# A change to a kernel

A Trainium2 kernel in raw Bass. Each change is traced through the code before it is run; then its result is given, and at the end why.

## The inputs

The reference program's inputs, by name, type and shape:

~~~text
L0_attn_x: float32 [8, 512, 128]
L0_attn_alpha: float32 []
L0_attn_Wq: float32 [128, 128]
L0_attn_bq: float32 [128]
L0_attn_Wk: float32 [128, 128]
L0_attn_bk: float32 [128]
L0_attn_Wv: float32 [128, 128]
L0_attn_bv: float32 [128]
L0_attn_W_o: float32 [16, 8, 8]
L0_attn_Wfc: float32 [128, 128]
L0_attn_bfc: float32 [128]
L0_ffn_router_w: float32 [8, 128]
L0_ffn_expert_bias: float32 [8]
L0_ffn_w1: float32 [8, 256, 128]
L0_ffn_w3: float32 [8, 256, 128]
L0_ffn_w2: float32 [8, 128, 256]
L0_ffn_sw1: float32 [2, 256, 128]
L0_ffn_sw3: float32 [2, 256, 128]
L0_ffn_sw2: float32 [2, 128, 256]
L1_attn_Wq: float32 [128, 128]
L1_attn_Wk: float32 [128, 128]
L1_attn_Wv: float32 [128, 128]
L1_attn_Wo: float32 [128, 128]
L1_ffn_w_g: float32 [8, 128]
L1_ffn_c_fc: float32 [8, 128, 512]
L1_ffn_c_proj: float32 [8, 512, 128]
~~~

## The kernel

This version passes the check below. Parts that the changes do not touch are left out, as marked.

~~~python
from contextlib import ExitStack
import concourse.bass as bass
from concourse import mybir
ALU = mybir.AluOpType
ACT = mybir.ActivationFunctionType
AX = mybir.AxisListType
F32 = mybir.dt.float32
F32R = mybir.dt.float32r
BF16 = mybir.dt.bfloat16
I32 = mybir.dt.int32
P = 128
B, S, D = 8, 512, 128
TOK = B * S
TPC = S // P
TILES = TOK // P
H, HD = 16, 8
# ... lines 17 to 24 left out
WIN = 2 * P
HALO = 64
# ... lines 27 to 29 left out
def macaron(nc, x, alpha, w_qkv0, bias_rows0, wo0, wo0_t, wfc0, router0, expert_bias, up0, down0,
            w_qkv1, wo1, router1, up1, down1, out, stop_after=99):
    ctx = ExitStack()
    with ctx:
# ... lines 34 to 37 left out
        ps = ctx.enter_context(nc.psum_tensor("ps", [P, 8, 512], F32))
        X = sb("X", [P, TILES, D])
        XT = sb("XT", [P, TOK])
        dn1 = sb("dn1", [P, U1, HB1, D])
        ident = sb("ident", [P, P])
        ident_b = sb("ident_b", [P, P], BF16)
        before = sb("before", [P, P], BF16)
# ... lines 45 to 58 left out
        xn = sb("xn", [P, TPC, D])
        xT_c = sb("xT_c", [P, S])
        alpha_s = sb("alpha_s", [P, 1])
        col = sb("col", [P, 24])
        load = {k: sem(f"load_{k}") for k in ("x", "up0", "up1", "rest", "small", "dn1")}
# ... lines 64 to 73 left out
        for n in names:
            kinds = ["tr_done", "xt_copied", "lg_done", "lg_copied", "var_ready", "rstd_ready", "xn_ready"]
            if n == "F1b":
                kinds = []
            if n in ("P", "F0a", "F1a"):
                kinds = [k for k in kinds if k != "lg_copied" and (k != "lg_done" or n == "P")]
            if n == "P":
                kinds.append("split_done")
            if n[0] == "F":
                kinds += ["split_done", "up_done", "pre_done", "hi_done", "lo_done", "down_done", "y_copied", "y_back", "x_added"]
                kinds += ["prod_done", "weighed"] if n[1] == "0" else ["sq_done", "lo_pool"]
# ... lines 85 to 91 stand in the diff
                          "t_ready", "y_exp", "pvh_done"]
            sems[n] = {k: sem(f"{n}_{k}") for k in kinds}
        ENGINES = 4
# ... lines 95 to 103 left out
        def norm_stats_vector(eng, s, i, c):
# ... lines 105 to 111 left out
            eng.tensor_scalar(var_eps[:, :], mv[:, :, 1], EPS, None, ALU.add).then_inc(s["var_ready"], 1)
# ... lines 113 to 119 left out
        def norm_logits_vector(eng, s, i, c, lay, bank=7):
            eng.wait_ge(s["lg_done"], i + 1)
            lg = ps[:, bank, 0:TPC * E].rearrange("p (t e) -> p t e", e=E)
            dst = logits[:, bass.ds(TPC * c, TPC), :]
            eng.tensor_tensor(dst, lg, ebias[:, lay, :].unsqueeze(1).to_broadcast([P, TPC, E]),
                              ALU.add).then_inc(s["lg_copied"], 1)
# ... lines 126 to 128 left out
        def norm_turn_tensor(eng, s, i, bank=6):
# ... lines 130 to 134 left out
        def norm_logits_tensor(eng, s, i, lay, bank=7):
# ... lines 136 to 141 left out
        def norm_scalar(eng, s, i, c, lay, bank=6):
            eng.wait_ge(s["tr_done"], i + 2)
            if lay is not None:
                eng.wait_ge(s["lg_copied"], i + 1)
            eng.activation(xT_c[:, :], ps[:, bank, :], ACT.Copy).then_inc(s["xt_copied"], 1)
            eng.activation(XT[:, bass.ds(c * S, S)], ps[:, bank, :], ACT.Copy).then_inc(s["xt_copied"], 1)
# ... lines 148 to 179 left out
        def split_gpsimd(eng, s, XS, c, p):
            hi, lo = XS[:, p, 0, :], XS[:, p, 1, :]
# ... lines 182 to 184 left out
            eng.tensor_tensor(lo, xt, hi.bitcast(F32), ALU.subtract).then_inc(s["split_done"], 1)
        def ffn_tensor(eng, s, lay, XS, hl, yT, w_hi, w_lo, dn_hi, dn_lo, nxt):
            U, HB, G = ffn_shape(lay)
# ... lines 188 to 191 left out
            def up(c, p, done, j):
# ... lines 193 to 198 left out
                for g in range(G):
                    bank = (j * G + g) % 4
# ... lines 201 to 205 left out
            def down(c, p, done, j):
# ... lines 207 to 216 left out
                y, hi, lo = ps[:, 4 + p, :], hl[:, 0, j % slots, :], hl[:, 1, j % slots, :]
# ... lines 218 to 220 left out
            def turn_back(c, p):
# ... lines 222 to 249 left out
        def gated_scalar(eng, s, h, hl, yT, nxt):
            U, HB, G = ffn_shape(0)
# ... lines 252 to 286 left out
        def squared_scalar(eng, s, h, hl, yT, nxt):
            U, HB, G = ffn_shape(1)
# ... lines 289 to 324 left out
        def gated_vector(eng, s, h, hl, nxt):
            U, HB, G = ffn_shape(0)
# ... lines 327 to 350 left out
        def squared_vector(eng, s, h, hl, cwb, loads, nxt):
            U, HB, G = ffn_shape(1)
# ... lines 353 to 386 left out
        def gated_gpsimd(eng, s, XS, h, cwb, loads, nxt):
            U, HB, G = ffn_shape(0)
# ... lines 389 to 405 left out
        def squared_gpsimd(eng, s, XS, h, hl, nxt):
            U, HB, G = ffn_shape(1)
# ... lines 408 to 429 left out
        def gate_gpsimd(eng):
            eng.tensor_tensor(gated[:, :], half_neg[:, 0:1], half_neg[:, 0:1], ALU.mult)
            eng.drain()
# ... lines 433 to 550 left out
        OUT = 7
# ... lines 552 to 557 left out
        def tail_steps(s, lay, rows_of, on, oT, rden, bank=OUT):
            def turn_out_tensor(eng, n, t):
                eng.wait_ge(s["ot_copied"], TPC * n)
                eng.wait_ge(s["on_ready"], TPC * n + t)
                for g in range(4):
                    last = eng.transpose(ps[:, bank, g * P:(g + 1) * P], rows_of(t, g), ident[:, :])
                last.then_inc(s["on_tr"], 1)
            def divide_vector(eng, n, t):
                eng.wait_ge(s["on_tr"], TPC * n + t + 1)
                v = ps[:, bank, :].rearrange("p (h r) -> p h r", r=32)
                eng.reciprocal(rden, v[:, :, HD])
                eng.drain()
                eng.tensor_tensor(on[:, t, :].rearrange("p (h d) -> p h d", d=HD), v[:, :, 0:HD],
                                  rden.unsqueeze(2).to_broadcast([P, H, HD]), ALU.mult).then_inc(s["on_ready"], 1)
            def turn_back_tensor(eng, n):
                eng.wait_ge(s["on_ready"], TPC * (n + 1))
                for t in range(TPC):
                    last = eng.transpose(ps[:, bank, t * P:(t + 1) * P], on[:, t, :], ident[:, :])
                last.then_inc(s["oT_tr"], 1)
            def copy_back_scalar(eng, n):
                eng.wait_ge(s["oT_tr"], n)
                eng.activation(oT[:, :], ps[:, bank, :], ACT.Copy).then_inc(s["oT_ready"], 1)
            def project_out_tensor(eng, n):
                eng.wait_ge(s["oT_ready"], n)
                for t in range(TPC):
                    last = eng.matmul(ps[:, bank, t * P:(t + 1) * P], oT[:, t * P:(t + 1) * P], out_w[lay][:, :],
                                      start=True, stop=True)
                last.then_inc(s["o_done"], 1)
            def residual_vector(eng, n, chunk):
                eng.wait_ge(s["o_done"], n)
                x_c = tiles_of(chunk)
                eng.tensor_tensor(x_c, x_c, ps[:, bank, :].rearrange("p (t d) -> p t d", d=D),
                                  ALU.add).then_inc(s["x_added"], 1)
            return (turn_out_tensor, divide_vector, turn_back_tensor, copy_back_scalar, project_out_tensor,
                    residual_vector)
        r0 = ExitStack()
        bq_s, bk, bv, bfc = (sb(n, [P, D], F32, r0) for n in ("bq_s", "bk", "bv", "bfc"))
# ... lines 595 to 599 left out
        with ExitStack() as st:
# ... lines 601 to 609 left out
            def body(block):
                s = sems["P"]
                @block.sync
                def _(eng):
# ... lines 614 to 627 left out
                def _(eng):
# ... lines 629 to 652 left out
                def _(eng):
# ... lines 654 to 673 left out
                def _(eng):
# ... lines 675 to 684 left out
                def _(eng):
# ... lines 686 to 702 left out
                    eng.wait_ge(load["small"], 16 * (12 + H))
# ... lines 704 to 715 left out
        def ffn_phase(name, lay, nxt):
# ... lines 717 to 720 left out
            U, HB, G = ffn_shape(lay)
            number = ["F0a", "F0b", "F1a", "F1b"].index(name)
# ... lines 723 to 725 left out
            with ExitStack() as st:
                XS = sb(f"{name}_xs", [P, 2, 2, S], F32R, st)
# ... lines 728 to 742 left out
                def body(block):
# ... lines 744 to 746 left out
                    def _(eng):
                        if lay == 1:
                            eng.wait_ge(bar, ENGINES * b0)
                            eng.dma_start(w_raw, up1).then_inc(load["up1"], 16)
                            eng.dma_start(dn1[:, :, :, :], down1).then_inc(load["dn1"], 16)
                        weights_sync(eng, s, lay, cw_t, cwb, m0 + 3, number)
                    @block.tensor
                    def _(eng):
# ... lines 755 to 758 left out
                        eng.wait_ge(dn_split, number + 1)
# ... lines 760 to 762 left out
                    def _(eng):
                        if lay == 1:
                            eng.wait_ge(load["up1"], 16 * load_number)
                            eng.activation(w_top, w_raw, ACT.Copy).then_inc(up1_top, 1)
                            eng.wait_ge(load["dn1"], 16 * load_number)
                        eng.activation(dn_hi[:, :, :, :], dn_raw[:, :, :, :], ACT.Copy).then_inc(dn_top, 1)
# ... lines 769 to 776 left out
                    def _(eng):
# ... lines 778 to 784 left out
                    def _(eng):
# ... lines 786 to 789 left out
                        eng.wait_ge(dn_top, number + 1)
# ... lines 791 to 798 left out
        def window(t):
            lo, hi = max(0, t * P - HALO), min(S, t * P - HALO + WIN)
            return lo, hi, lo - (t * P - HALO), hi - (t * P - HALO)
        def attn0():
# ... lines 803 to 811 stand in the diff
            state["bar"] += 1
            state["step"] += 5
            with ExitStack() as st:
                def ab(n, shape, dt=F32):
# ... lines 816 to 851 stand in the diff
                    @block.gpsimd
                    def _(eng):
# ... lines 854 to 862 stand in the diff
                            return a[:, :, :, k * HD:(k + 1) * HD].rearrange("p t h r -> p (t h) r")
                        def rows_q(k, p):
                            q3 = qs[:, 0].rearrange("p t (h d) -> p (t h) d", d=HD)
# ... lines 866 to 872 left out
                        def rows_k(k):
                            k3 = qs[:, 1].rearrange("p t (h d) -> p (t h) d", d=HD)
                            gate_gpsimd(eng)
                            eng.tensor_copy(three(KA, 0), k3)
                            eng.tensor_copy(three(KA, 2), k3)
# ... lines 878 to 908 stand in the diff
                        barrier(eng, b0)
                    @block.scalar
                    def _(eng):
# ... lines 912 to 914 left out
                        eng.wait_ge(step, n0 + 3)
                        eng.activation(col[:, 22:23], ps[:, 0, 0:1], ACT.Exp, scale=-1.0).then_inc(step, 1)
                        def input_scalar(chunk):
# ... lines 918 to 956 stand in the diff
                                    take_turned(number, KT[:, (g + 1) % 4, :])
                                if n % 4 == 1:
                                    take_turned(number, QT[:, (g + 1) % 2, :])
                                if n % 4 == 2:
                                    if first and g == 0:
# ... lines 962 to 993 stand in the diff
                    @block.vector
                    def _(eng):
                        norm_credits_vector(eng, s, nxt)
# ... lines 997 to 1009 left out
                        eng.tensor_tensor(col[:, 18:19], col[:, 20:21], col[:, 8:9], ALU.mult)
                        eng.tensor_scalar(col[:, 21:22], col[:, 16:17], col[:, 19:20], 1.0 / (B * D), ALU.mult, ALU.mult)
                        eng.drain()
# ... lines 1013 to 1018 stand in the diff
                        eng.scalar_tensor_tensor(out=dist[:, 1, :], in0=dist[:, 0, :], scalar=-1.0, in1=dist[:, 0, :],
                                                 op0=ALU.mult, op1=ALU.max)
                        eng.drain()
# ... lines 1022 to 1034 left out
                        def take_q(k):
                            eng.wait_ge(s["pj_done"], 3 * k + 1)
                            if not (isinstance(k, int) and k == 0):
                                eng.wait_ge(s["asm_done"], 2 * k - 1)
                            eng.scalar_tensor_tensor(out=qs[:, 0],
# ... lines 1040 to 1042 left out
                                                     op0=ALU.mult, op1=ALU.add).then_inc(s["qs_ready"], 1)
                        def take_k(k):
                            eng.wait_ge(s["pj_done"], 3 * k + 2)
                            if not (isinstance(k, int) and k == 0):
                                eng.wait_ge(s["asm_done"], 2 * k)
# ... lines 1048 to 1067 stand in the diff
                            for n in range(UNITS):
                                maxima(c, p, n)
                                if n == 0:
# ... lines 1071 to 1086 stand in the diff
                        norm_apply_vector(eng, s, B, B - 2)
# ... lines 1088 to 1094 stand in the diff
                        norm_logits_vector(eng, s, B + 1, B - 1, nxt, SPARE)
                        barrier(eng, b0)
                    @block.tensor
                    def _(eng):
                        norm_credits_tensor(eng, s)
                        eng.sem_inc(s["on_tr"], TPC)
                        eng.wait_ge(step, n0 + 2)
                        eng.matmul(ps[:, 0, 0:1], ones_f[:, :], col[:, 20:21], start=True, stop=True).then_inc(step, 1)
                        def project(part):
                            for t in range(TPC):
                                last = eng.matmul(ps[:, SPARE, t * P:(t + 1) * P], xa[:, t * P:(t + 1) * P],
                                                  qkv_w[lay][:, part * D:(part + 1) * D], start=True, stop=True)
                            last.then_inc(s["pj_done"], 1)
                        def turn(number, src, g):
                            eng.wait_ge(s["taken"], number)
                            for t in range(TPC):
                                last = eng.transpose(
                                    ps[:, TURN, t * P:(t + 1) * P],
                                    src[:, t, 4 * g:4 * g + 4, :].rearrange("p h r -> p (h r)").bitcast(F32),
# ... lines 1114 to 1180 stand in the diff
                                    if first and g == 0:
# ... lines 1182 to 1193 stand in the diff
                                        eng.wait_ge(s["asm_done"], 2 * (c + 2))
                                    turn(number, KA, (g + 1) % 4)
                                if n % 4 == 1:
                                    turn(number, QA[:, p if g < 3 else 1 - p], (g + 1) % 4)
                                if n % 4 == 2:
                                    if g > 0:
                                        eng.wait_ge(s["m_ready"], c * HALVES + 8 * g)
                                        turn(number, QA[:, p], g - 1)
                                    elif not first:
                                        eng.wait_ge(s["m_ready"], c * HALVES)
                                        turn(number, QA[:, 1 - p], 3)
                                    else:
                                        eng.wait_ge(s["taken"], number)
                                        eng.sem_inc(s["qk_tr"], 1)
                                u = n - BEHIND
                                if u >= 0:
# ... lines 1210 to 1255 stand in the diff
                            turn_out(eng, B, t)
                        turn_back(eng, B)
                        project_out(eng, B)
# ... lines 1259 to 1263 left out
        def attn1():
# ... lines 1265 to 1268 left out
            GR = H // 2
            UR, YR = 4, 6
            SETS = H // 4
            PAIRS = H // 2
# ... lines 1273 to 1276 left out
            VC = 16
            with ExitStack() as st:
                def ab(n, shape, dt=F32):
                    return sb(f"{name}_{n}", shape, dt, st)
                oT = ab("oT", [P, S])
                xa = ab("xa", [P, S])
                rden = ab("rden", [P, H])
                VA = ab("VA", [P, (TPC * H + 1) * VC])
                QT = ab("QT", [P, GR, S], F32R)
                KT = ab("KT", [P, GR, S], F32R)
                OT = ab("OT", [P, SETS, S])
                Um = ab("U", [P, UR, TPC, S])
                Y = ab("Y", [P, YR - 2, TPC, S])
# ... lines 1290 to 1293 left out
                TURN = 3
# ... lines 1295 to 1299 left out
                def y_two(m, h):
                    n = y_number(m, h)
                    two = Y[:, n:n + 2] if n < YR - 2 else y_more[:, 0:2]
# ... lines 1303 to 1307 left out
                QA = up1_hi[:, :, :].rearrange("p u n -> p (u n)").rearrange("p (h r) -> p h r", r=64)
                KA = up1_lo[:, :, :].rearrange("p u n -> p (u n)").rearrange("p (h r) -> p h r", r=64)
                on = xn
# ... lines 1311 to 1328 left out
                def load_rows_gpsimd(eng, c):
                    eng.wait_ge(s["k_done"], c + 1)
                    gate(eng)
                    eng.tensor_copy(xa[:, :], XT[:, bass.ds(((c + 1) % B) * S, S)]).then_inc(s["xa_ready"], 1)
                def load_values_gpsimd(eng, c, first):
# ... lines 1334 to 1336 left out
                    eng.tensor_copy(xT_c[:, :], XT[:, bass.ds(c * S, S)]).then_inc(s["xv_ready"], 1)
# ... lines 1338 to 1350 left out
                def take_k_vector(eng, k, bank):
# ... lines 1352 to 1358 left out
                    eng.scalar_tensor_tensor(out=KA[:, :, 8:16], in0=k3, scalar=-2.0, in1=KA[:, :, 0:8].bitcast(F32),
                                             op0=ALU.mult, op1=ALU.subtract).then_inc(s["k_taken"], 1)
# ... lines 1361 to 1419 left out
                    eng.tensor_copy((QT, KT)[i % 2][:, i // 2, :], ps[:, bank, :]).then_inc(s["turned"], 1)
# ... lines 1421 to 1469 left out
                    eng.tensor_copy(OT[:, g, :], ps[:, OUT, :]).then_inc(s["ot_copied"], 1)
# ... lines 1471 to 1631 left out
                        eng.sem_inc(s["on_tr"], TPC)
                        eng.sem_inc(s["pvh_done"], 1)
                        def outputs(c, m, pair, kts):
                            if kts[0] == 0:
                                eng.wait_ge(s["y_exp"], c * H + 2 * pair + 2)
                                if pair == 0:
                                    eng.wait_ge(s["v_taken"], c + 1)
                                if pair % 2 == 0:
                                    eng.wait_ge(s["ot_copied"], c * SETS + pair // 2)
                            for kt in kts:
                                for h in (2 * pair, 2 * pair + 1):
                                    j = 32 * (h % 4)
                                    v0 = (kt * H + h) * VC
                                    last = eng.matmul(ps[j:j + 32, OUT, :], VA[:, v0:v0 + 32], y_slot(m, h)[:, kt, :],
                                                      start=(kt == 0), stop=(kt == TPC - 1))
                            if kts[-1] == TPC - 1:
                                last.then_inc(s["pvh_done"], 1)
# ... lines 1649 to 1808 left out
    w1 = np.concatenate([a["L0_ffn_sw1"], a["L0_ffn_w1"]], 0)
# ... lines 1810 to 1839 left out
~~~

## The check

Each version is built for the chip and then run in the instruction-level simulator with its race detector on. The run must end, and the outputs must be finite and agree with the reference within bounds. A version can fail by a data race, a semaphore race, a deadlock, NaN or inf, wrong values, a read of memory that it has not written, or a refusal by the build. The simulator fills memory that was never written with NaN and refuses most reads of bytes that still belong to an earlier tile. The race detector takes semaphore waits and drains, with what follows from them, as order. Queue order serves between TensorE's matmuls and transposes, except in the row-tile case below; on another engine it does not order a compute instruction's write after an earlier compute instruction's read, whatever the distance. It also counts as data races, when nothing orders them, two engines on one PSUM bank and 32-partition quadrant, reads included; two matmuls from different row tiles of one tiling mode into one bank and quadrant; and two Pool instructions in which different Q7 cores both read or both write the same 16 partitions, the cores being counted from each operand's start partition. A wait on an engine's compute instruction covers its earlier compute instructions. Most reads of SBUF or PSUM bytes last written under another tensor's name are refused, padding included.

## Change 1, to the kernel above

~~~diff
--- before.py
+++ after.py
@@ -85,7 +85,7 @@
             if n[0] == "A":
                 kinds += ["asm_done", "qk_tr", "ot_copied", "on_tr", "on_ready", "oT_tr", "oT_ready", "o_done", "x_added"]
             if n == "A0":
-                kinds += ["xs_ready", "pj_done", "qs_ready", "v_taken", "va_ready", "taken", "sc_done", "half_begun", "m_ready", "s2_done", "exp_done", "pv_done"]
+                kinds += ["xs_ready", "pj_done", "qs_ready", "v_taken", "va_ready", "taken", "kz_ready", "sc_done", "half_begun", "m_ready", "s2_done", "exp_done", "pv_done"]
             if n == "A1":
                 kinds += ["q_done", "k_done", "v_done", "q_taken", "k_taken", "v_taken", "sums_ready", "sides_ready",
                           "recip_ready", "xa_ready", "xv_ready", "turned", "d_done", "g_done", "dp_vector", "u_ready", "s_ready",
@@ -803,9 +803,8 @@
             name, lay, nxt = "A0", 0, 0
             UNITS = 4 * TPC
             HALVES = 2 * UNITS
-            PAIRS = UNITS // 2
             TURNED = 3 * TPC
-            BEHIND, LAST = 7, 8
+            BEHIND, LAST = 8, 9
             TURN, OUT0, SPARE = 3, 6, 7
             s = sems[name]
             b0, n0 = state["bar"], state["step"]
@@ -816,36 +815,32 @@
                     return sb(f"{name}_{n}", shape, dt, st)
                 QA = ab("QA", [P, 2, TPC, H, 32], F32R)
                 KA = ab("KA", [P, TPC, H, 32], F32R)
-                VA = ab("VA", [P, 2, TPC, H, 32])
+                VA = ab("VA", [P, TPC, H, 32])
                 QT = ab("QT", [P, 2, S], F32R)
                 KT = ab("KT", [P, 4, S], F32R)
-                QM = ab("QM", [P, 2, S], F32R)
-                OT = ab("OT", [P, 2, 4, S])
+                KZ = ab("KZ", [P, 2, 4, S], F32R)
+                QZ = ab("QZ", [P, 2, 4, S], F32R)
+                OT = ab("OT", [P, 4, S])
                 rden = ab("rden", [P, H])
-                on = ab("on", [P, TPC, D])
-                oT = ab("oT", [P, S])
-                PT = dn1[:, :, :, :].rearrange("p u b d -> p (u b d)").rearrange("p (n j q) -> p n j q", n=2, j=4)
+                on, oT = xn, xT_c
+                PT = dn1[:, :, :, :].rearrange("p u b d -> p (u b d)").rearrange("p (n k b q) -> p n k b q", n=4, k=2, b=2)
                 xa = ab("xa", [P, S])
                 qs = ab("qs", [P, 2, TPC, D])
                 v_new = ab("v_new", [P, TPC, D])
-                OT_of = [OT[:, p] for p in range(2)]
-                tails = [tail_steps(s, lay, lambda t, g, p=p: OT_of[p][:, g, t * P:(t + 1) * P], on, oT, rden[:, :], SPARE)
-                         for p in range(2)]
-                dist = OT[:, 0, 0:2, :].rearrange("p a q -> p (a q)").rearrange("p (a w) -> p a w", w=WIN)
-                dist_i = OT[:, 0, 2, 0:WIN].bitcast(I32)
+                (turn_out, divide, turn_back, copy_back, project_out, residual) = tail_steps(
+                    s, lay, lambda t, g: OT[:, g, t * P:(t + 1) * P], on, oT, rden[:, :], SPARE)
+                dist = OT[:, 0:2, :].rearrange("p a q -> p (a q)").rearrange("p (a w) -> p a w", w=WIN)
+                dist_i = OT[:, 2, 0:WIN].bitcast(I32)
                 mask = ab("mask", [P, WIN])
+                own = ab("own", [P, 4])
                 mask_b = ab("mask_b", [P, 2 * WIN], BF16)
                 pad_ready = sem("A0_pad_ready")
                 def older(c):
                     return (c + (B - 2)) % B
                 def half_bank(h):
                     return h % 3
-                def half_of(h):
-                    return h // 8, (h % 8) // 4, h % 4
-                def span(m2):
-                    _, _, a, _ = window(2 * m2)
-                    _, _, _, b = window(2 * m2 + 1)
-                    return a, WIN + b
+                def two(bank, w0, w1):
+                    return ps[:, bank, :].rearrange("p (b w) -> p b w", b=2)[:, :, w0:w1]
                 def group_turn(n):
                     return (n // 4) * 3 + n % 4
                 def body(block):
@@ -854,9 +849,11 @@
                         eng.iota(dist_i, pattern=[[1, WIN]], base=-HALO, channel_multiplier=-1)
                         eng.memset(QA[:, :, :, :, :].rearrange("p c t h r -> p (c t h r)").bitcast(F32), 0.0)
                         eng.memset(KA[:, :, :, :].rearrange("p t h r -> p (t h r)").bitcast(F32), 0.0)
-                        eng.memset(VA[:, :, :, :, :].rearrange("p c t h r -> p (c t h r)"), 0.0)
+                        eng.memset(VA[:, :, :, :].rearrange("p t h r -> p (t h r)"), 0.0)
+                        for a in (QZ,):
+                            eng.memset(a[:, :, :, :].rearrange("p n j q -> p (n j q)").bitcast(F32), 0.0)
                         eng.drain()
-                        eng.memset(VA[:, :, :, :, HD:HD + 1].rearrange("p c t h r -> p (c t h) r"), 1.0)
+                        eng.memset(VA[:, :, :, HD:HD + 1], 1.0)
                         eng.memset(KA[:, :, :, 3 * HD:3 * HD + 1].bitcast(F32), 1.0)
                         eng.drain().then_inc(pad_ready, 1)
                         def three(a, k):
@@ -878,31 +875,43 @@
                             eng.drain()
                             eng.tensor_tensor(three(KA, 1), k3, three(KA, 0).bitcast(F32), ALU.subtract)
                             eng.drain().then_inc(s["asm_done"], 1)
-                        def values(k, p):
-                            eng.tensor_tensor(VA[:, p, :, :, 0:HD],
-                                              v_new[:, :, :].rearrange("p t (h d) -> p t h d", d=HD),
-                                              bv[:, :].rearrange("p (h d) -> p h d", d=HD).unsqueeze(1)
-                                              .to_broadcast([P, TPC, H, HD]), ALU.add).then_inc(s["va_ready"], 1)
+                        def spread(number, g):
+                            eng.wait_ge(s["taken"], number + 1)
+                            gate_gpsimd(eng)
+                            for j in range(4):
+                                last = eng.tensor_scalar(KZ[:, g % 2, j, :], KT[:, g, :].bitcast(F32), own[:, j:j + 1],
+                                                         None, ALU.mult)
+                            last.then_inc(s["kz_ready"], 1)
+                        def values(c, done, m):
+                            if done:
+                                eng.wait_ge(s["pv_done"], UNITS * (c - 1) + 13 + m)
+                            eng.tensor_tensor(VA[:, m, :, 0:HD], v_new[:, m, :].rearrange("p (h d) -> p h d", d=HD),
+                                              bv[:, :].rearrange("p (h d) -> p h d", d=HD),
+                                              ALU.add).then_inc(s["va_ready"], 1)
                         eng.wait_ge(s["qs_ready"], 1)
                         rows_q(0, 0)
                         eng.wait_ge(s["qs_ready"], 2)
                         rows_k(0)
-                        eng.wait_ge(s["v_taken"], 1)
-                        values(0, 0)
+                        spread(0, 0)
                         def chunk(c, p, done):
+                            turned = 2 + TURNED * c
+                            spread(turned, 1)
                             norm_gpsimd(eng, s, c)
                             x_c = tiles_of(c)
                             eng.tensor_tensor(x_c, x_c, bfc[:, :].unsqueeze(1).to_broadcast([P, TPC, D]), ALU.add)
+                            spread(turned + 3, 2)
+                            eng.wait_ge(s["v_taken"], c + 1)
+                            values(c, done, 0)
+                            values(c, done, 1)
                             eng.wait_ge(s["qs_ready"], 2 * (c + 1) + 1)
-                            eng.wait_ge(s["qk_tr"], 2 + TURNED * c + 3)
+                            eng.wait_ge(s["qk_tr"], turned + 3)
                             rows_q(c + 1, 1 - p)
+                            values(c, done, 2)
+                            values(c, done, 3)
+                            spread(turned + 6, 3)
                             eng.wait_ge(s["qs_ready"], 2 * (c + 2))
-                            eng.wait_ge(s["qk_tr"], 2 + TURNED * c + 7)
                             rows_k(c + 1)
-                            eng.wait_ge(s["v_taken"], c + 2)
-                            if done:
-                                eng.wait_ge(s["pv_done"], PAIRS * c)
-                            values(c + 1, 1 - p)
+                            spread(turned + 9, 0)
                         all_chunks(eng, chunk)
                         norm_gpsimd(eng, s, B)
                         norm_gpsimd(eng, s, B + 1)
@@ -918,39 +927,44 @@
                             eng.activation(xa[:, :], XT[:, bass.ds(chunk * S, S)], ACT.Copy).then_inc(s["xs_ready"], 1)
                         def take_v(k):
                             eng.wait_ge(s["pj_done"], 3 * (k + 1))
+                            if not (isinstance(k, int) and k == 0):
+                                eng.wait_ge(s["va_ready"], TPC * k)
                             eng.activation(v_new[:, :, :].rearrange("p t d -> p (t d)"), ps[:, SPARE, :],
                                            ACT.Copy).then_inc(s["v_taken"], 1)
                         def take_turned(number, dst):
                             eng.wait_ge(s["qk_tr"], number + 1)
                             eng.activation(dst, ps[:, TURN, :], ACT.Copy).then_inc(s["taken"], 1)
+                        def take_shifted(number, dst):
+                            eng.wait_ge(s["qk_tr"], number + 1)
+                            for j in range(4):
+                                r = 32 * j
+                                last = eng.activation(dst[r:r + 32, j, :], ps[r:r + 32, TURN, :], ACT.Copy)
+                            last.then_inc(s["taken"], 1)
                         def weights(c, u):
-                            n, pair = UNITS * c + u, PAIRS * c + u // 2
-                            m2 = u // 2 % 2
-                            a, b = span(m2)
+                            m, n = u % 4, UNITS * c + u
+                            _, _, w0, w1 = window(m)
                             for i in range(2):
                                 eng.wait_ge(s["s2_done"], 2 * n + i + 1)
-                                if not (isinstance(pair, int) and pair < 2):
-                                    eng.wait_ge(s["pv_done"], pair - 1)
-                                eng.activation(PT[:, m2, 2 * (u % 2) + i, a:b], ps[:, 4 + i, a:b],
+                                if not (isinstance(n, int) and n < 4):
+                                    eng.wait_ge(s["pv_done"], n - 3)
+                                eng.activation(PT[:, m, i, :, w0:w1], two(4 + i, w0, w1),
                                                ACT.Exp).then_inc(s["exp_done"], 1)
-                        def copy_out(c, p, g):
-                            eng.wait_ge(s["pv_done"], PAIRS * c + 2 * g + 2)
-                            eng.wait_ge(s["on_tr"], TPC * c)
-                            eng.activation(OT[:, p, g, :], ps[:, OUT0, :], ACT.Copy).then_inc(s["ot_copied"], 1)
-                        copy_back = tails[0][3]
+                        def copy_out(c, g):
+                            eng.wait_ge(s["pv_done"], UNITS * c + 4 * g + 4)
+                            eng.wait_ge(s["on_tr"], TPC * (c + 1))
+                            eng.activation(OT[:, g, :], ps[:, OUT0, :], ACT.Copy).then_inc(s["ot_copied"], 1)
                         input_scalar(0)
-                        take_v(0)
                         take_turned(0, KT[:, 0, :])
                         take_turned(1, QT[:, 0, :])
                         def chunk(c, p, done):
                             first = done == 0
                             for n in range(UNITS):
-                                if n % 4 == 3:
+                                if n % 4 == (LAST + 3) % 4:
                                     v = n - LAST
                                     if v >= 0:
-                                        copy_out(c, p, v // 4)
+                                        copy_out(c, v // 4)
                                     elif not first:
-                                        copy_out(c - 1, 1 - p, (v + UNITS) // 4)
+                                        copy_out(c - 1, (v + UNITS) // 4)
                                 g = n // 4
                                 number = 2 + TURNED * c + group_turn(n)
                                 if n % 4 == 0:
@@ -962,32 +976,32 @@
                                         eng.wait_ge(s["qk_tr"], number + 1)
                                         eng.sem_inc(s["taken"], 1)
                                     else:
-                                        take_turned(number, QM[:, (g + 3) % 2, :])
+                                        take_shifted(number, QZ[:, (g + 3) % 2])
                                 u = n - BEHIND
                                 if u >= 0:
                                     weights(c, u)
                                 elif not first:
                                     weights(c - 1, u + UNITS)
+                                if n == 1:
+                                    take_v(c)
                                 if n == 2:
-                                    norm_scalar(eng, s, c, older(c), nxt, SPARE)
-                                if n == 3:
                                     eng.wait_ge(s["pj_done"], 3 * (c + 1))
                                     input_scalar((c + 1) % B)
-                                if n == 7:
-                                    take_v(c + 1)
-                                if n == 12 and not first:
+                                if n == 3:
+                                    norm_scalar(eng, s, c, older(c), nxt, SPARE)
+                                if n == 13 and not first:
                                     copy_back(eng, c)
                         all_chunks(eng, chunk)
-                        for n in range(LAST + 1):
+                        for n in range(LAST):
+                            if n % 4 == (LAST + 3) % 4 and n < LAST - 1:
+                                copy_out(B - 1, (n - LAST + UNITS) // 4)
                             if n == 2:
-                                take_turned(2 + TURNED * B, QM[:, 1, :])
-                            if n == 3:
-                                copy_out(B - 1, 1, 2)
+                                take_shifted(2 + TURNED * B, QZ[:, 1])
                             if n < BEHIND:
                                 weights(B - 1, n + UNITS - BEHIND)
-                            if n == 2:
+                            if n == 3:
                                 norm_scalar(eng, s, B, B - 2, nxt, SPARE)
-                        copy_out(B - 1, 1, 3)
+                        copy_out(B - 1, 3)
                         copy_back(eng, B)
                         norm_scalar(eng, s, B + 1, B - 1, nxt, SPARE)
                         barrier(eng, b0)
@@ -1013,6 +1027,8 @@
                         eng.scalar_tensor_tensor(out=col[:, 20:21], in0=col[:, 18:19], scalar=ident[:, 0:1],
                                                  in1=col[:, 21:22], op0=ALU.mult, op1=ALU.add)
                         eng.drain().then_inc(step, 1)
+                        eng.tensor_reduce(own[:, :], ident[:, :].rearrange("p (j r) -> p j r", r=32)[:, :, 0:3 * HD],
+                                          AX.X, ALU.add)
                         eng.wait_ge(pad_ready, 1)
                         eng.tensor_copy(dist[:, 0, :], dist_i)
                         eng.drain()
@@ -1048,20 +1064,20 @@
                             eng.tensor_tensor(qs[:, 1], ps[:, SPARE, :].rearrange("p (t d) -> p t d", d=D),
                                               bk[:, :].unsqueeze(1).to_broadcast([P, TPC, D]),
                                               ALU.add).then_inc(s["qs_ready"], 1)
-                        divide, residual = tails[0][1], tails[0][5]
                         take_q(0)
                         take_k(0)
                         def maxima(c, p, n):
-                            for h in (2 * n, 2 * n + 1):
-                                g, t2, j = half_of(h)
+                            g, t = n // 4, n % 4
+                            _, _, w0, w1 = window(t)
+                            for i in range(2):
+                                h = 2 * n + i
                                 eng.wait_ge(s["sc_done"], c * HALVES + h + 1)
                                 eng.sem_inc(s["half_begun"], 1)
-                                for t in (2 * t2, 2 * t2 + 1):
-                                    _, _, w0, w1 = window(t)
-                                    part = ps[:, half_bank(h), (t % 2) * WIN + w0:(t % 2) * WIN + w1]
+                                for b in range(2):
+                                    part = ps[:, half_bank(h), b * WIN + w0:b * WIN + w1]
                                     last = eng.tensor_tensor_reduce(
                                         part, part, mask[:, w0:w1], -1.0, 3e38, ALU.add, ALU.min,
-                                        QA[:, p, t, 4 * g + j, 3 * HD:3 * HD + 1].bitcast(F32))
+                                        QA[:, p, t, 4 * g + 2 * i + b, 3 * HD:3 * HD + 1].bitcast(F32))
                                 last.then_inc(s["m_ready"], 1)
                         def chunk(c, p, done):
                             first = done == 0
@@ -1071,16 +1087,16 @@
                                     norm_stats_vector(eng, s, c, older(c))
                                 if n == 1:
                                     norm_apply_vector(eng, s, c, older(c))
-                                if n == 4:
+                                if n == 5:
                                     norm_logits_vector(eng, s, c, older(c), nxt, SPARE)
-                                if n == 5:
+                                if n == 6:
                                     take_q(c + 1)
-                                if n == 6:
+                                if n == 7:
                                     take_k(c + 1)
                                 if not first:
                                     if 8 <= n < 8 + TPC:
                                         divide(eng, c, n - 8)
-                                    if n == 14:
+                                    if n == 15:
                                         residual(eng, c, last_chunk(c))
                         all_chunks(eng, chunk)
                         norm_stats_vector(eng, s, B, B - 2)
@@ -1088,7 +1104,6 @@
                         norm_logits_vector(eng, s, B, B - 2, nxt, SPARE)
                         for t in range(TPC):
                             divide(eng, B, t)
-                        eng.wait_ge(s["va_ready"], B + 1)
                         residual(eng, B, B - 1)
                         norm_stats_vector(eng, s, B + 1, B - 1)
                         norm_apply_vector(eng, s, B + 1, B - 1)
@@ -1114,67 +1129,56 @@
                                     ident[:, :])
                             last.then_inc(s["qk_tr"], 1)
                         def scores(c, n, first):
-                            for h in (2 * n, 2 * n + 1):
-                                g, t2, j = half_of(h)
+                            g, t = n // 4, n % 4
+                            lo, hi, w0, w1 = window(t)
+                            for i in range(2):
+                                h = 2 * n + i
                                 if h >= 3:
                                     eng.wait_ge(s["m_ready"], c * HALVES + h - 2)
                                 elif not first and h < 2:
                                     eng.wait_ge(s["m_ready"], c * HALVES + h - 1)
-                                r = 32 * j
-                                for t in (2 * t2, 2 * t2 + 1):
-                                    lo, hi, w0, w1 = window(t)
-                                    last = eng.matmul(ps[:, half_bank(h), (t % 2) * WIN + w0:(t % 2) * WIN + w1],
-                                                      QT[r:r + 24, g % 2, t * P:(t + 1) * P],
-                                                      KT[r:r + 24, g, lo:hi], start=True, stop=True)
-                                last.then_inc(s["sc_done"], 1)
+                                eng.matmul(two(half_bank(h), w0, w1), QT[:, g % 2, t * P:(t + 1) * P],
+                                           KZ[:, g % 2, 2 * i:2 * i + 2, lo:hi], start=True,
+                                           stop=True).then_inc(s["sc_done"], 1)
                         def shifted(c, u, taken=None):
-                            g, m2 = u // 4, u // 2 % 2
+                            g, m = u // 4, u % 4
                             n = UNITS * c + u
-                            a, b = span(m2)
-                            if u % 4 == 0:
+                            lo, hi, w0, w1 = window(m)
+                            if m == 0:
                                 eng.wait_ge(s["taken"], taken or 2 + TURNED * c + (6, 9, 12, 15)[g])
                             for i in range(2):
-                                r = 32 * (2 * (u % 2) + i)
                                 if not (isinstance(n, int) and n == 0):
                                     eng.wait_ge(s["exp_done"], 2 * n - 1 + i)
-                                eng.matmul(ps[:, 4 + i, a:b], ident_b[:, :], mask_b[:, a:b], start=True, stop=False,
-                                           skip_group_check=True)
-                                for m in (2 * m2, 2 * m2 + 1):
-                                    lo, hi, w0, w1 = window(m)
-                                    last = eng.matmul(ps[:, 4 + i, (m % 2) * WIN + w0:(m % 2) * WIN + w1],
-                                                      KT[r:r + 25, g, m * P:(m + 1) * P], QM[r:r + 25, g % 2, lo:hi],
-                                                      start=False, stop=True, skip_group_check=True)
-                                last.then_inc(s["s2_done"], 1)
-                        def outputs(c, p, u):
-                            if u % 2 == 0:
-                                return
-                            g, m2 = u // 4, u // 2 % 2
+                                eng.matmul(two(4 + i, w0, w1), ident_b[:, :],
+                                           mask_b[:, :].rearrange("p (b w) -> p b w", b=2)[:, :, w0:w1], start=True,
+                                           stop=False, skip_group_check=True)
+                                eng.matmul(two(4 + i, w0, w1), KT[:, g, m * P:(m + 1) * P],
+                                           QZ[:, g % 2, 2 * i:2 * i + 2, lo:hi], start=False, stop=True,
+                                           skip_group_check=True).then_inc(s["s2_done"], 1)
+                        def outputs(c, u):
+                            g, m = u // 4, u % 4
                             n = UNITS * c + u
+                            lo, hi, w0, w1 = window(m)
                             eng.wait_ge(s["exp_done"], 2 * n + 2)
-                            if u == 1:
-                                eng.wait_ge(s["va_ready"], c + 1)
-                            if m2 == 0 and not (isinstance(n, int) and n == 1):
+                            if g == 0:
+                                eng.wait_ge(s["va_ready"], TPC * c + m + 1)
+                            if m == 0 and not (isinstance(n, int) and n == 0):
                                 eng.wait_ge(s["ot_copied"], TPC * c + g)
-                            for m in (2 * m2, 2 * m2 + 1):
-                                lo, hi, w0, w1 = window(m)
-                                for j in range(4):
-                                    last = eng.matmul(ps[32 * j:32 * j + 32, OUT0, lo:hi], VA[:, p, m, 4 * g + j, :],
-                                                      PT[:, m2, j, (m % 2) * WIN + w0:(m % 2) * WIN + w1],
-                                                      start=(m == 0), stop=(m == TPC - 1), skip_group_check=True)
+                            for j in range(4):
+                                last = eng.matmul(ps[32 * j:32 * j + 32, OUT0, lo:hi], VA[:, m, 4 * g + j, :],
+                                                  PT[:, m, j // 2, j % 2, w0:w1], start=(m == 0), stop=(m == TPC - 1),
+                                                  skip_group_check=True)
                             last.then_inc(s["pv_done"], 1)
                         eng.wait_ge(s["xs_ready"], 1)
                         project(0)
                         eng.wait_ge(s["qs_ready"], 1)
                         project(1)
-                        eng.wait_ge(s["qs_ready"], 2)
-                        project(2)
                         eng.wait_ge(step, n0 + 5)
                         eng.wait_ge(s["asm_done"], 2)
                         turn(0, KA, 0)
                         turn(1, QA[:, 0], 0)
                         def chunk(c, p, done):
                             first = done == 0
-                            turn_out, turn_back, project_out = (tails[1 - p][k] for k in (0, 2, 4))
                             for n in range(UNITS):
                                 g = n // 4
                                 if n % 4 == 0:
@@ -1182,12 +1186,13 @@
                                         eng.wait_ge(s["taken"], 2)
                                     else:
                                         eng.wait_ge(s["taken"], TURNED * c + (1, 4, 7, 10)[g])
+                                    eng.wait_ge(s["kz_ready"], TPC * c + g + 1)
                                 scores(c, n, first)
                                 v = n - LAST
                                 if v >= 0:
-                                    outputs(c, p, v)
+                                    outputs(c, v)
                                 elif not first:
-                                    outputs(c - 1, 1 - p, v + UNITS)
+                                    outputs(c - 1, v + UNITS)
                                 number = 2 + TURNED * c + group_turn(n)
                                 if n % 4 == 0:
                                     if g == 3:
@@ -1210,46 +1215,44 @@
                                     shifted(c, u)
                                 elif not first:
                                     shifted(c - 1, u + UNITS)
-                                if n == 2:
-                                    eng.wait_ge(s["v_taken"], c + 1)
+                                if n == 1:
+                                    eng.wait_ge(s["qs_ready"], 2 * (c + 1))
                                     if done == 2:
                                         eng.wait_ge(s["x_added"], c - 1)
+                                    project(2)
+                                if n == 3:
+                                    eng.wait_ge(s["v_taken"], c + 1)
                                     norm_turn_tensor(eng, s, c, SPARE)
-                                if n == 4:
+                                if n == 5:
                                     norm_logits_tensor(eng, s, c, nxt, SPARE)
-                                if n == 5:
+                                if n == 6:
                                     eng.wait_ge(s["lg_copied"], c + 2)
                                     eng.wait_ge(s["xs_ready"], c + 2)
                                     project(0)
-                                if n == 6:
+                                if n == 7:
                                     eng.wait_ge(s["qs_ready"], 2 * (c + 1) + 1)
                                     project(1)
-                                if n == 7:
-                                    eng.wait_ge(s["qs_ready"], 2 * (c + 2))
-                                    project(2)
                                 if not first:
                                     if n == 8:
-                                        eng.wait_ge(s["v_taken"], c + 2)
+                                        eng.wait_ge(s["qs_ready"], 2 * (c + 2))
                                     if 8 <= n < 8 + TPC:
                                         turn_out(eng, c, n - 8)
                                     if n == 12:
                                         turn_back(eng, c)
-                                    if n == 13:
+                                    if n == 14:
                                         project_out(eng, c)
                         all_chunks(eng, chunk)
-                        turn_out, turn_back, project_out = (tails[1][k] for k in (0, 2, 4))
                         for n in range(LAST):
-                            outputs(B - 1, 1, n + UNITS - LAST)
+                            outputs(B - 1, n + UNITS - LAST)
                             if n == 2:
                                 eng.wait_ge(s["m_ready"], B * HALVES)
                                 turn(2 + TURNED * B, QA[:, 1], 3)
                             if n < BEHIND:
-                                shifted(B - 1, n + UNITS - BEHIND, 2 + TURNED * B + 1)
-                            if n == 2:
-                                eng.wait_ge(s["v_taken"], B + 1)
+                                shifted(B - 1, n + UNITS - BEHIND, 2 + TURNED * B + 1 if n == 4 else None)
+                            if n == 3:
                                 eng.wait_ge(s["x_added"], B - 1)
                                 norm_turn_tensor(eng, s, B, SPARE)
-                            if n == 4:
+                            if n == 5:
                                 norm_logits_tensor(eng, s, B, nxt, SPARE)
                         eng.wait_ge(s["lg_copied"], B + 2)
                         for t in range(TPC):
~~~

### Trace

1. Hunks in order.
- Semaphore list: adds "kz_ready".
- Constants: PAIRS removed; BEHIND 8, LAST 9.
- Buffers: VA and OT single; QM removed; KZ, QZ [P,2,4,S] and own [P,4] new; on/oT become xn/xT_c; PT re-viewed as [P,4,2,2,256].
- GpSimd: QZ memset, `spread` into KZ, `values` per key tile, a qk_tr wait removed.
- Scalar: `take_shifted`, per-unit `weights`, `copy_out` moved, v taken at n=1.
- Vector: own; unit order (two heads per bank, one tile); norm steps, take_q/take_k and residual moved; tail va_ready wait removed.
- Tensor: full-row scores and shifted into banks 0-2 and 4-5, outputs into bank 6, project(2) at n=1, bank 7 schedule moved.

2. Space. Removed: VA 8 KiB, QM 4, OT 8, on 2, oT 2, so 24 KiB. Added: KZ 16, QZ 16 and 16 bytes. The net is about +8 KiB per partition. The other buffers are left out, so no total can be formed.

3. Does anything read unwritten KZ, given `for a in (QZ,):` skips it? `spread` writes KZ[:, g % 2, j, :] for all j, all 128 partitions and all 512 columns, so no zeroing is needed. QZ needs zeros, because `take_shifted` writes only 32 rows per j. The memset, drain and later kz_ready come from the same engine, and scores wait kz_ready. PT has 4·2·2·256 = 4096 elements, equal to the old 2·4·512; outputs read exactly the written w0:w1.

4. own: the sum of ident over the first 24 of each 32 columns is 1 on rows 32j..32j+23. KZ row 24 is therefore zero, and QT's stale maximum there (zero at first, finite later) adds nothing. The shifted product uses QZ with row 24 and KT's 1.0. own is written on vector before take_q; GpSimd waits qs_ready 2 before spread(0,0). Ordered.

5. KZ overwrite. spread(turned,1) writes KZ[1], last read by scores group 3 of the previous chunk. It waits taken turned+1, whose turn is issued at n=0 after those scores. The turn's qk_tr covers earlier tensor work, as matmuls complete in program order in the Trainium skill's TensorE page. Group 2: turn at n=4, after group 0's scores. Group 3: n=8. Next group 0: n=12, after group 2's scores. Wait counts at tensor: 4c+1..4c+4, matching spread(0,0) plus four per chunk.

6. KT and QZ reuse. KT[0] is read by shifted at n=8..11 and rewritten after the turn at n=12. KT[1]: n=12..15, next turn n=0. KT[2]: next chunk n=0..3, turn n=4. KT[3]: n=4..7, turn n=8. BEHIND=8 just fits. QZ for group g is filled from the turn at 4g+6; the earlier group g-2 was last read at n=4g+3. The taken counts 6, 9, 12, 15 match. The tail's n=4 is u=12 and waits 2+12B+1.

7. Removed `eng.wait_ge(s["qk_tr"], 2 + TURNED * c + 7)` before rows_k: may KA be overwritten early? `spread(turned + 6, 3)` waits taken turned+7, which follows qk_tr turned+7. That line closes it.

8. PSUM banks. Scores: h%3, h>=3 waits m_ready h-2; across chunks h=0 waits 32c-1, releasing old h=30 in bank 0. Banks 4/5: exp_done 2n-1+i is the exp of unit n-1, bank i. One scores matmul spans up to 2·256=512 columns, one bank. Row tiles disappear. Bank 6: start at m=0 clears each quadrant's bank, and m=1..3 add or overwrite by bit; the next m=0 waits ot_copied.

9. PT: weights wait pv_done n-3, which is unit n-4 with the same m. VA: values wait 16(c-1)+13+m, the g=3 unit of that m; outputs at g=0 wait 4c+m+1. v_new: take_v(c) waits va_ready 4c.

10. OT single. copy_out(c-1,3) is at n=8 (v=-1, unit 15), before turn_out n=8 waiting ot_copied 4c. copy_out(c,0) at n=12 waits on_tr 4(c+1); turn_outs at 8..11 supply 4, with the credit of 4. Chunk 0 passes on the credit. Chunk 7 needs 32 = 4+28. Tail n=0,4 copy groups 1,2, then 3.

11. Can `on, oT = xn, xT_c` collide with the norm? norm_turn at n=3 reads xn; divide at n=8 waits on_tr from a later transpose. The printed residual waits o_done, after turn_back's reads, before the next norm apply on vector. xT_c: copy_back waits oT_tr, after the logits at n=5. The next norm_scalar waits tr_done, from a transpose issued after project_out. norm_gpsimd's body is left out; it likely writes only rstd there.

12. Bank 7 over a middle chunk: project(2) n=1 after qs_ready 2(c+1) and, for done 2, x_added c-1; norm_turn after v_taken c+1; project(0) after lg_copied c+2; project(1) after take_q; turn_out after qs_ready 2(c+2); residual n=15. pj_done gives 3c+3 by n=1; xa is replaced at n=2 only after that. In the tail project(2) has no counterpart, nor has take_v.

13. Is there a wait cycle? GpSimd goes: spread 1 (tensor n=0), norm, spread 2 (n=4), values 0,1 (n=5,6), rows_q (n=6), values 2,3 (n=7,8), spread 3 (n=8), rows_k (n=7), spread 0 (n=12). Tensor needs these at n=4, n=3, n=8, n=9.., n=13, n=11.., n=12, n=12/13 and next n=0. Each is later than its cause. values(3) waits unit 15, issued at n=8 after kz group 2. Scalar n=12 waits on_tr from n=11. No cycle.

14. Removed tail va_ready wait before residual: GpSimd's bfc add to X of chunk 7 precedes spread 2, whose kz_ready the tensor waited, and o_done follows. Closed by the group kz_ready wait. Residual to norm_stats on vector already stands adjacent in the tail; norm_stats's own body is partly left out.

15. Operands: activation slices start at partitions 0/32/64/96; Pool operands all start at 0 and stay out of PSUM. QZ's memset goes through a float32 view while matmul reads float32r; no printed line shows a refusal.

16. Forecast: no fault followed from the printed lines. The riskiest accesses are xn/xT_c sharing, closed by `eng.wait_ge(s["o_done"], n)` and the tr_done wait, and KZ reuse, closed by `eng.wait_ge(s["taken"], number + 1)`. Residual risk is space and the float32r memset. A pass is expected.

Verdict before the run: it passes the check (chance of passing: 77 in 100).

### Result

The version passed the check. It also gave the right result on a Trainium2 chip.

## Why change 1 passed

A near version failed with a data race:

~~~text
RaceCondition: Serialization hazard (Pool instruction with Q7 core 0 reading SBUF partitions 32-47 then Pool instruction with Q7 core 2 reading SBUF partitions 32-47): the earlier instruction is Pool instruction #203 and engine Pool is only synchronized with Pool instructions through #201 when the current instruction issues; two Q7 cores both reading, or both writing, the same 16 SBUF partitions at the same time can corrupt data and hang the Pool engine (seen on trn2 hardware). Make the Pool engine wait for the earlier instruction's completion before it issues the current one.
Earlier instruction:
[cut]
~~~

From that version to this one:

~~~diff
--- before.py
+++ after.py
@@ -833,4 +833,5 @@
                 dist_i = OT[:, 2, 0:WIN].bitcast(I32)
                 mask = ab("mask", [P, WIN])
+                own = ab("own", [P, 4])
                 mask_b = ab("mask_b", [P, 2 * WIN], BF16)
                 pad_ready = sem("A0_pad_ready")
@@ -850,5 +851,5 @@
                         eng.memset(KA[:, :, :, :].rearrange("p t h r -> p (t h r)").bitcast(F32), 0.0)
                         eng.memset(VA[:, :, :, :].rearrange("p t h r -> p (t h r)"), 0.0)
-                        for a in (KZ, QZ):
+                        for a in (QZ,):
                             eng.memset(a[:, :, :, :].rearrange("p n j q -> p (n j q)").bitcast(F32), 0.0)
                         eng.drain()
@@ -879,6 +880,6 @@
                             gate_gpsimd(eng)
                             for j in range(4):
-                                r = 32 * j
-                                last = eng.tensor_copy(KZ[r:r + 24, g % 2, j, :], KT[r:r + 24, g, :].bitcast(F32))
+                                last = eng.tensor_scalar(KZ[:, g % 2, j, :], KT[:, g, :].bitcast(F32), own[:, j:j + 1],
+                                                         None, ALU.mult)
                             last.then_inc(s["kz_ready"], 1)
                         def values(c, done, m):
@@ -1027,4 +1028,6 @@
                                                  in1=col[:, 21:22], op0=ALU.mult, op1=ALU.add)
                         eng.drain().then_inc(step, 1)
+                        eng.tensor_reduce(own[:, :], ident[:, :].rearrange("p (j r) -> p j r", r=32)[:, :, 0:3 * HD],
+                                          AX.X, ALU.add)
                         eng.wait_ge(pad_ready, 1)
                         eng.tensor_copy(dist[:, 0, :], dist_i)
@@ -1246,5 +1249,5 @@
                                 turn(2 + TURNED * B, QA[:, 1], 3)
                             if n < BEHIND:
-                                shifted(B - 1, n + UNITS - BEHIND, 2 + TURNED * B + 1)
+                                shifted(B - 1, n + UNITS - BEHIND, 2 + TURNED * B + 1 if n == 4 else None)
                             if n == 3:
                                 eng.wait_ge(s["x_added"], B - 1)
~~~

The easiest place to break is `spread` on GpSimd. The rule comes from the check and the message: two Pool instructions race, when nothing orders them, if different Q7 cores both read or both write the same 16 partitions, cores being counted from each operand's start.

The near version copied `KT[r:r+24, g, :]` into `KZ[r:r+24, g % 2, j, :]` with `r = 32 * j`. At j=1 the operand starts at 32, so core 0 reads partitions 32-47. For an operand starting at 0, core 2 reads 32-47. The message names those cores, with Pool synchronized only through #201. The earlier instruction, #203, is likely the j=1 copy; the later one is cut off.

This version reads `KT[:, g, :]` and writes `KZ[:, g % 2, j, :]` from partition 0, so each core keeps its own 16 partitions. The multiplication by `own[:, j:j + 1]` does the row selection. It also writes every row, which makes a KZ memset unnecessary. `own` is ready because `spread(0, 0)` follows the wait for `qs_ready` 2, which vector increments after the reduction.

Queue order would not have helped: the Trainium skill's GPSIMD page says consecutive Pool instructions are no barrier between cores.

The trace in hindsight. Step 15 holds the deciding fact, "Pool operands all start at 0", but treats it as operand legality and never applies the core rule; "all" also reaches past the printed lines, since `norm_gpsimd` and part of `rows_q` are left out. Steps 3 to 5 correctly close the full-row write, the values of `own` and the reuse of KZ. Step 11 rested partly on a guess about the left-out `norm_gpsimd`. The result settles the space total of step 2 and the float32r memset of step 15: the build accepted both.

To carry over. When Pool work moves between partition slices and full tiles, compare each operand's start partition with its Pool neighbours', reads against reads included; a per-partition 0/1 scalar on full tiles, as here, keeps every core on its own partitions.
